# A change to a kernel

A Trainium2 kernel in raw Bass. Each change is traced through the code before it is run; then its result is given, and at the end why.

## The inputs

From the reference program:

~~~python
kernel_name = 'mk_flamingo_gated_d1_seqx_r2_a8a510'
~~~

The reference program's inputs, by name, type and shape:

~~~text
x: float32 [2, 2048, 512]
ctx_1024: float32 [2, 154, 512]
g_xattn: float32 [1]
g_ffn: float32 [1]
L0_ffn_gate_w: float32 [8, 512]
L0_ffn_expert_w: float32 [8, 512, 512]
~~~

## The kernel

This version passes the check below. Parts that the changes do not touch are left out, as marked.

~~~python
from contextlib import ExitStack
import concourse.bass as bass
from concourse import mybir
ALU = mybir.AluOpType
ACT = mybir.ActivationFunctionType
F32 = mybir.dt.float32
BF16 = mybir.dt.bfloat16
U32 = mybir.dt.uint32
AX = mybir.AxisListType
P = 128
BIG = 1e30
EPS = 1e-5
def flamingo_block(nc, x_d, ctx_d, gx_d, gf_d, gate_d, exp_d, out_d):
    B, T, C = x_d.shape
    S = ctx_d.shape[1]
    E = gate_d.shape[0]
    CH = C // P
    NT = B * T // P
    GT = 4
    NG = NT // GT
    GW = GT * P
    GB = NG // B
    SM = P
    SR = S - SM
    NB = 32
    LN = B * NB
    W = T // NB
    W1 = W + 1
    NS = S + NB - 1
    PAD = NB - 1
    ROWS = S + 2 * PAD
    CS = 16
    NC = -(-NS // CS)
    DR = 3
    RR = 4
    dist_d = nc.dram_tensor("dist_rows", (B, ROWS, T), F32, kind="Internal").ap()
    path_d = nc.dram_tensor("path_rows", (B, ROWS, T), BF16, kind="Internal").ap()
    with ExitStack() as ctx:
        def sb(name, shape, dt=F32):
            return ctx.enter_context(nc.sbuf_tensor(name, shape, dt))
        def sem(name):
            return ctx.enter_context(nc.semaphore(name))
        psum = ctx.enter_context(nc.psum_tensor("psum", [P, 8, 512], F32))
        x = sb("tokens", [P, NT, C])
        big = sb("big", [P, CH, B * T])
        xT = big
        expT = big[:, :, :].rearrange("p c n -> p (c n)").rearrange("p (e c d) -> p e c d", e=E, c=CH)
        prow = sb("prow", [P, 2 * B * T], BF16)
        bbrow = prow[0:1, :].bitcast(F32)
        pmain = prow[:, 0:B * T].rearrange("p (b t) -> p b t", b=B)
        prest = prow[:, B * T:2 * B * T].rearrange("p (b t) -> p b t", b=B)
# ... lines 52 to 64 left out
        ident = sb("ident", [P, P])
        ones = sb("ones", [1, P])
        am = sb("am", [P, B, C])
        ar = sb("ar", [SR, B, C])
        aT = sb("aT", [P, B, CH, S])
        aam = sb("aam", [P, B])
        aar = sb("aar", [SR, B])
        sm = sb("sm", [P, B, 3, C], BF16)
        srp = sb("srp", [SR, B, 3, C], BF16)
        srs = sb("srs", [3 * SR, B, C], BF16)
        eps = sb("eps", [P, 1])
        gates = sb("gates", [P, 2])
        tgates = sb("tgates", [P, 2])
        stage = sb("stage", [P, 2, GT, C])
        st6 = sb("st6", [P, NT, 6])
        mv = sb("mv", [P, NT, 2])
        std = sb("std", [P, NT])
        rstd = sb("rstd", [P, NT])
        bb = sb("bb", [P, NT])
        dsq = sb("dsq", [P, 2, GW])
        dst = sb("dst", [P, 2, GW])
        gw = sb("gw", [E, C])
        gwT = sb("gwT", [P, CH, E])
        sc = sb("sc", [P, 4, NT])
        logit, top, topi, topf, wts = (
            prow[:, 2 * k * NT * E:2 * (k + 1) * NT * E].bitcast(U32 if k == 2 else F32)
            .rearrange("p (t e) -> p t e", e=E) for k in range(5))
        iot = sb("iot", [P, E])
        wtmp = sb("wtmp", [P, 2, E])
        x2T = dsq[:, :, :].rearrange("p h (c n) -> p h c n", c=CH)
        s_x = [sem(f"x_in{g}") for g in range(NG)]
        s_ctx = sem("ctx_in")
        s_pad = sem("pads_out")
        s_const = sem("consts")
        s_pc = sem("pool_chain")
        s_vc = sem("dve_chain")
        s_ac = sem("act_chain")
        s_ctxv = sem("ctx_scaled")
        s_aTp = sem("ctx_transposed")
        s_aT = sem("ctxT_copied")
        s_rest = sem("rest_stacked")
        s_stat = sem("stats")
        s_std = sem("std")
# ... lines 108 to 135 left out
        s_e = sem("aligned")
        s_x1 = sem("x1")
        s_x1s = sem("x1_stats")
        s_ln = sem("ln2")
        s_ln2 = sem("ln2_std")
        s_xn2 = sem("xn2")
        s_t2 = sem("x2T_tr")
        s_t2c = sem("x2T_copied")
        s_lg = sem("logits")
        s_lgc = sem("logits_copied")
        s_gt = sem("gating")
        s_gte = sem("gating_exp")
        s_wts = sem("weights")
        s_yn = sem("yn")
        s_yt = sem("yt")
        s_yc = sem("yc")
        s_y = sem("y")
        s_ya = sem("y_added")
        s_out = [sem(f"out{i}") for i in range(2)]
        block = ctx.enter_context(nc.Block())
        x_v = x_d.rearrange("b (g k p) c -> (b g) p k c", k=GT, p=P)
        out_v = out_d.rearrange("b (t p) c -> (b t) p c", p=P)
        exp_v = exp_d.rearrange("e (k p) c -> e p k c", p=P)
        def skewed(tensor, b, s0, n):
            base = tensor[b, s0:s0 + n, (NB - 1) * W:NB * W]
            return bass.AP(base.tensor, base.offset, [[T - W, NB], [T, n], [1, W]])
        def tile_of(t):
            return x[:, bass.ds(t, 1), :].rearrange("p o c -> p (o c)")
        def column_of(a, t, j):
            return a[:, bass.ds(t, 1), j:j + 1].rearrange("p o c -> p (o c)")
        PATH_CHUNKS = [(148, 185), (111, 148), (74, 111), (37, 74), (0, 37)]
        @block.sync
        def _(sp):
            sp.dma_start(am[:, :, :], ctx_d[:, 0:SM, :].rearrange("b p c -> p b c")).then_inc(s_ctx, 16)
            sp.dma_start(ar[:, :, :], ctx_d[:, SM:S, :].rearrange("b p c -> p b c")).then_inc(s_ctx, 16)
            sp.dma_start(gates[:, 0:1], bass.AP(gx_d.tensor, gx_d.offset, [[0, P], [1, 1]])).then_inc(s_ctx, 16)
            sp.dma_start(gates[:, 1:2], bass.AP(gf_d.tensor, gf_d.offset, [[0, P], [1, 1]])).then_inc(s_ctx, 16)
            for g in range(NG):
                sp.dma_start(x[:, GT * g:GT * g + GT, :], x_v[g]).then_inc(s_x[g], 16)
            sp.dma_start(gw[:, :], gate_d).then_inc(s_gin, 16)
            sp.wait_ge(s_const, 4)
            for b in range(B):
# ... lines 178 to 218 left out
            with sp.Fori(0, NT // 2) as i:
                for h in range(2):
                    sp.wait_ge(s_ya, (2 * E) * i + E * (h + 1))
                    sp.dma_start(out_v[bass.ds(2 * i + h, 1), :, :].rearrange("o p c -> p (o c)"),
                                 x[:, bass.ds(2 * i + h, 1), :].rearrange("p o c -> p (o c)")).then_inc(s_out[h], 16)
            for h in range(2):
                sp.wait_ge(s_out[h], 16 * NT // 2)
        @block.gpsimd
        def _(pool):
            nc.gpsimd.memset(ident[:, :], 0.0).then_inc(s_pc, 1)
            nc.gpsimd.memset(ones[:, :], 1.0).then_inc(s_const, 1)
            nc.gpsimd.memset(bigtile[:, :], BIG).then_inc(s_const, 1)
            nc.gpsimd.iota(iot[:, :], [[1, E]], base=0, channel_multiplier=0,
                           allow_small_or_imprecise_dtypes=True).then_inc(s_const, 1)
            pool.wait_ge(s_pc, 1)
            nc.gpsimd.affine_select(out=ident[:, :], in_=ident[:, :], compare_op=ALU.not_equal, fill=1.0, base=0,
                                    pattern=[[-1, P]], channel_multiplier=1).then_inc(s_const, 1)
            pool.wait_ge(s_tr, CH * NG)
            for e in range(E):
                if e >= 2:
                    pool.wait_ge(s_wt, CH * (e - 1))
                pool.dma_start(stage[:, e % 2, :, :], exp_v[e]).then_inc(s_w[e % 2], 16)
            pool.wait_ge(s_ctxv, 2 + 5 * B * 2)
            for b in range(B):
                for j in range(3):
                    pool.dma_start(srs[j * SR:(j + 1) * SR, b, :], srp[:, b, j, :]).then_inc(s_rest, 16)
        @block.vector
        def _(v):
# ... lines 247 to 293 left out
            def copies(g):
                for c in range(0, CH, 2):
                    v.wait_ge(s_tr, CH * g + c + 1)
                    v.tensor_copy(xT[:, c, g * GW:(g + 1) * GW], psum[:, c % 2, :]).then_inc(s_trv, 1)
# ... lines 298 to 370 left out
            v.nop().then_inc(s_x1, 2)
            for g in range(NG):
                v.wait_ge(s_x[g], 32)
                with v.Fori(GT // 2 * g, GT // 2 * (g + 1)) as i:
                    for h in range(2):
                        t = 2 * i + h
                        v.wait_ge(s_e, t + 1)
                        v.scalar_tensor_tensor(tile_of(t), psum[:, h, :], tgates[:, 0:1], tile_of(t),
                                               ALU.mult, ALU.add).then_inc(s_x1, 1)
                        v.wait_ge(s_x1, t + 3)
                        v.bn_stats(st6[:, bass.ds(t, 1), :].rearrange("p o c -> p (o c)"),
                                   tile_of(t)).then_inc(s_x1s, 1)
            v.wait_ge(s_x1s, NT)
            ln = [0]
            def lnk(ins):
                ln[0] += 1
                ins.then_inc(s_ln, 1)
                v.wait_ge(s_ln, ln[0])
            me, mo = st6[:, :, 1], st6[:, :, 4]
            lnk(v.tensor_tensor(sc[:, 0, :], me, mo, ALU.add))
            lnk(v.tensor_scalar(mv[:, :, 0], sc[:, 0, :], 0.5, None, ALU.mult))
            lnk(v.tensor_tensor(sc[:, 1, :], me, mo, ALU.subtract))
            lnk(v.tensor_tensor(sc[:, 2, :], sc[:, 1, :], sc[:, 1, :], ALU.mult))
            lnk(v.tensor_tensor(sc[:, 3, :], st6[:, :, 2], st6[:, :, 5], ALU.add))
            lnk(v.tensor_scalar(sc[:, 3, :], sc[:, 3, :], 1.0 / C, None, ALU.mult))
            lnk(v.scalar_tensor_tensor(mv[:, :, 1], sc[:, 2, :], 0.25, sc[:, 3, :], ALU.mult, ALU.add))
            v.wait_ge(s_ln2, 1)
            lnk(v.reciprocal(rstd[:, :], std[:, :]))
            def normalise(t, h, done):
                v.tensor_scalar(stage[:, h, 0, :], tile_of(t), column_of(mv, t, 0), rstd[:, bass.ds(t, 1)],
                                ALU.subtract, ALU.mult).then_inc(done, 1)
            for h in range(2):
                normalise(h, h, s_xn2)
            with v.Fori(1, NT // 2) as i:
                for h in range(2):
                    v.wait_ge(s_t2, 2 * i + h - 1)
                    normalise(2 * i + h, h, s_xn2)
            v.wait_ge(s_lgc, NT + 2)
            for t in range(NT):
                v.max(top[:, t, :], logit[:, t, :]).then_inc(s_gt, 1)
            v.wait_ge(s_gt, NT)
            for t in range(NT):
                v.max_index(topi[:, t, :], top[:, t, :], logit[:, t, :]).then_inc(s_gt, 1)
            lnk(v.tensor_tensor(sc[:, 0, :], top[:, :, 1], top[:, :, 0], ALU.subtract))
            v.wait_ge(s_gt, 2 * NT)
            lnk(v.tensor_copy(topf[:, :, 0:2], topi[:, :, 0:2]))
            v.wait_ge(s_gte, 1)
            lnk(v.tensor_scalar(sc[:, 2, :], sc[:, 1, :], 1.0, None, ALU.add))
            lnk(v.reciprocal(sc[:, 3, :], sc[:, 2, :]))
            lnk(v.tensor_scalar(sc[:, 2, :], sc[:, 3, :], tgates[:, 1:2], None, ALU.mult))
            lnk(v.tensor_tensor(sc[:, 3, :], sc[:, 1, :], sc[:, 2, :], ALU.mult))
            for t in range(NT):
                v.tensor_scalar(wts[:, t, :], iot[:, :], topf[:, t, 0:1], sc[:, 2, t:t + 1], ALU.is_equal, ALU.mult)
                lnk(v.tensor_scalar(wtmp[:, t % 2, :], iot[:, :], topf[:, t, 1:2], sc[:, 3, t:t + 1],
                                    ALU.is_equal, ALU.mult))
                v.tensor_tensor(wts[:, t, :], wts[:, t, :], wtmp[:, t % 2, :], ALU.add).then_inc(s_wts, 1)
            v.wait_ge(s_wts, NT)
            for h in range(2):
                normalise(h, h, s_yn)
            def experts(i, more):
                for h in range(2):
                    if more:
                        v.wait_ge(s_yt, 2 * i + h + 1)
                        normalise(2 * i + h + 2, h, s_yn)
                for h in range(2):
                    t = 2 * i + h
                    for e in range(E):
                        v.wait_ge(s_y, t * E + e + 1)
                        if e:
                            v.wait_ge(s_ya, t * E + e)
                        v.scalar_tensor_tensor(tile_of(t), psum[:, 4 + e % 4, :], column_of(wts, t, e), tile_of(t),
                                               ALU.mult, ALU.add).then_inc(s_ya, 1)
            with v.Fori(0, NT // 2 - 1) as i:
                experts(i, True)
            experts(NT // 2 - 1, False)
        @block.scalar
        def _(act):
# ... lines 448 to 472 left out
            def copies(g):
                for c in range(1, CH, 2):
                    act.wait_ge(s_tr, CH * g + c + 1)
                    nc.scalar.copy(xT[:, c, g * GW:(g + 1) * GW], psum[:, c % 2, :]).then_inc(s_tra, 1)
                act.wait_ge(s_bbp, g + 1)
                nc.scalar.copy(bbrow[:, g * GW:(g + 1) * GW], psum[0:1, 4, :]).then_inc(s_bbr, 1)
# ... lines 479 to 509 left out
            act.wait_ge(s_ln, 7)
            nc.scalar.activation(std[:, :], mv[:, :, 1], ACT.Sqrt, bias=eps[:, 0:1]).then_inc(s_ln2, 1)
            act.nop().then_inc(s_lgc, 2)
            with act.Fori(0, NT // 2) as i:
                for h in range(2):
                    t = 2 * i + h
                    act.wait_ge(s_t2, t + 1)
                    nc.scalar.copy(x2T[:, h, :, :].rearrange("p c n -> p (c n)"), psum[:, h, :]).then_inc(s_t2c, 1)
                    act.wait_ge(s_lg, t + 1)
                    nc.scalar.copy(logit[:, bass.ds(t, 1), :].rearrange("p o c -> p (o c)"),
                                   psum[:, 2 + h, 0:E]).then_inc(s_lgc, 1)
            act.wait_ge(s_ln, 9)
            nc.scalar.activation(sc[:, 1, :], sc[:, 0, :], ACT.Exp).then_inc(s_gte, 1)
            with act.Fori(0, NT // 2) as i:
                for h in range(2):
                    t = 2 * i + h
                    act.wait_ge(s_yt, t + 1)
                    nc.scalar.copy(x2T[:, h, :, :].rearrange("p c n -> p (c n)"), psum[:, h, :]).then_inc(s_yc, 1)
        @block.tensor
        def _(pe):
            pe.wait_ge(s_const, 4)
# ... lines 531 to 599 left out
            for b in range(B):
                with pe.Fori(0, NT // 2 // B) as i:
                    for h in range(2):
                        t = (NT // B) * b + 2 * i + h
                        pe.wait_ge(s_x1, t + 1)
                        cols = bass.ds((2 * i + h) * P, P)
                        for j in range(3):
                            nc.tensor.matmul(psum[:, h, :], pmain[:, b, cols], sm[:, b, j, :],
                                             start=(j == 0), stop=False)
                        nc.tensor.matmul(psum[:, h, :], prest[0:3 * SR, b, cols], srs[:, b, :],
                                         start=False, stop=True).then_inc(s_e, 1)
            pe.wait_ge(s_x1, NT + 2)
            with pe.Fori(0, NT // 2) as i:
                for h in range(2):
                    t = 2 * i + h
                    pe.wait_ge(s_xn2, t + 1)
                    pe.wait_ge(s_lgc, t + 1)
                    for c in range(CH):
                        ins = nc.tensor.transpose(psum[:, h, c * P:(c + 1) * P], stage[:, h, 0, c * P:(c + 1) * P],
                                                  ident[:, :])
                    ins.then_inc(s_t2, 1)
                    pe.wait_ge(s_t2c, t + 1)
                    for c in range(CH):
                        ins = nc.tensor.matmul(psum[:, 2 + h, 0:E], x2T[:, h, c, :], gwT[:, c, :],
                                               start=(c == 0), stop=(c == CH - 1))
                    ins.then_inc(s_lg, 1)
            pe.wait_ge(s_lgc, NT + 2)
            def turn(t, h):
                pe.wait_ge(s_yn, t + 1)
                for c in range(CH):
                    ins = nc.tensor.transpose(psum[:, h, c * P:(c + 1) * P], stage[:, h, 0, c * P:(c + 1) * P],
                                              ident[:, :])
                ins.then_inc(s_yt, 1)
            turn(0, 0)
            turn(1, 1)
            pe.wait_ge(s_wts, NT)
            def experts(i, more, first=False):
                for h in range(2):
                    t = 2 * i + h
                    pe.wait_ge(s_yc, t + 1)
                    for e in range(E):
                        if not (first and h == 0 and e < 4):
                            pe.wait_ge(s_ya, t * E + e - 3)
                        for c in range(CH):
                            ins = nc.tensor.matmul(psum[:, 4 + e % 4, :], x2T[:, h, c, :], expT[:, e, c, :],
                                                   start=(c == 0), stop=(c == CH - 1))
                        ins.then_inc(s_y, 1)
                    if more:
                        turn(t + 2, h)
            experts(0, True, True)
            with pe.Fori(1, NT // 2 - 1) as i:
                experts(i, True)
            experts(NT // 2 - 1, False)
_INS = ['x', 'ctx_1024', 'g_xattn', 'g_ffn', 'L0_ffn_gate_w', 'L0_ffn_expert_w']
_OUTS = [((2, 2048, 512), 'float32')]
def kernel(**inputs):
# ... lines 656 to 661 left out
    for name in _INS:
        a = _np.ascontiguousarray(inputs[name])
        arrays[f"in_{name}_dram"] = a
        args.append(nc.dram_tensor(f"in_{name}_dram", a.shape, _mybir.dt.from_np(a.dtype), kind="ExternalInput").ap())
    for i, (shape, dtype) in enumerate(_OUTS):
        dt = _mybir.dt.from_np(_np.dtype(dtype))
        args.append(nc.dram_tensor(f"out_{i}_dram", shape, dt, kind="ExternalOutput").ap())
# ... lines 669 to 673 left out
~~~

## The check

Each version is built for the chip and then run in the instruction-level simulator with its race detector on. The run must end, and the outputs must be finite and agree with the reference within bounds. A version can fail by a data race, a semaphore race, a deadlock, NaN or inf, wrong values, a read of memory that it has not written, or a refusal by the build. The simulator fills memory that was never written with NaN and refuses most reads of bytes that still belong to an earlier tile. The race detector takes semaphore waits and drains, with what follows from them, as order. Queue order serves between TensorE's matmuls and transposes, except in the row-tile case below; on another engine it does not order a compute instruction's write after an earlier compute instruction's read, whatever the distance. It also counts as data races, when nothing orders them, two engines on one PSUM bank and 32-partition quadrant, reads included; two matmuls from different row tiles of one tiling mode into one bank and quadrant; and two Pool instructions in which different Q7 cores both read or both write the same 16 partitions, the cores being counted from each operand's start partition. A wait on an engine's compute instruction covers its earlier compute instructions. Most reads of SBUF or PSUM bytes last written under another tensor's name are refused, padding included.

## Change 1, to the kernel above

~~~diff
--- before.py
+++ after.py
@@ -6,6 +6,7 @@
 F32 = mybir.dt.float32
 BF16 = mybir.dt.bfloat16
 U32 = mybir.dt.uint32
+I32 = mybir.dt.int32
 AX = mybir.AxisListType
 P = 128
 BIG = 1e30
@@ -33,6 +34,14 @@
     NC = -(-NS // CS)
     DR = 3
     RR = 4
+    K = 2
+    TB = NT // B
+    KT = K * TB
+    JT = KT + E - 1
+    U3 = 3
+    assert JT % U3 == 0
+    slots_d = [nc.dram_tensor(f"slots_in{b}", (JT * P, C), F32, kind="Internal").ap() for b in range(B)]
+    slots_o = [nc.dram_tensor(f"slots_out{b}", (JT * P, C), F32, kind="Internal").ap() for b in range(B)]
     dist_d = nc.dram_tensor("dist_rows", (B, ROWS, T), F32, kind="Internal").ap()
     path_d = nc.dram_tensor("path_rows", (B, ROWS, T), BF16, kind="Internal").ap()
     with ExitStack() as ctx:
@@ -65,12 +74,12 @@
         ident = sb("ident", [P, P])
         ones = sb("ones", [1, P])
         am = sb("am", [P, B, C])
-        ar = sb("ar", [SR, B, C])
+        ar = sb("ar", [P, B, C])
         aT = sb("aT", [P, B, CH, S])
         aam = sb("aam", [P, B])
         aar = sb("aar", [SR, B])
         sm = sb("sm", [P, B, 3, C], BF16)
-        srp = sb("srp", [SR, B, 3, C], BF16)
+        srp = big[0:SR, CH - 1, B * T - B * 3 * C // 2:].bitcast(BF16).rearrange("p (b j c) -> p b j c", b=B, j=3)
         srs = sb("srs", [3 * SR, B, C], BF16)
         eps = sb("eps", [P, 1])
         gates = sb("gates", [P, 2])
@@ -81,17 +90,40 @@
         std = sb("std", [P, NT])
         rstd = sb("rstd", [P, NT])
         bb = sb("bb", [P, NT])
-        dsq = sb("dsq", [P, 2, GW])
-        dst = sb("dst", [P, 2, GW])
+        work = sb("work", [P, 4, GW])
+        dsq, dst, yout = work[:, 0:2, :], work[:, 2:4, :], work[:, 0:U3, :]
         gw = sb("gw", [E, C])
         gwT = sb("gwT", [P, CH, E])
         sc = sb("sc", [P, 4, NT])
-        logit, top, topi, topf, wts = (
-            prow[:, 2 * k * NT * E:2 * (k + 1) * NT * E].bitcast(U32 if k == 2 else F32)
-            .rearrange("p (t e) -> p t e", e=E) for k in range(5))
+        af, rf = (a[:, :, :].rearrange("p b c -> p (b c)") for a in (am, ar))
+        logit, top, topi, topf = (
+            rf[:, k * NT * E:(k + 1) * NT * E].bitcast(U32 if k == 2 else F32)
+            .rearrange("p (t e) -> p t e", e=E) for k in range(4))
+        N = E * KT
+        upto = af[:, 0:N]
+        place = af[:, N:2 * N]
+        more = af[:, 2 * N:2 * N + E * TB]
+        ntl = af[:, 2 * N + E * TB:2 * N + E * TB + E]
+        tend = sb("tend", [P, E])
+        tbeg = sb("tbeg", [P, E])
+        slotf = sb("slotf", [P, KT])
+        hot = sb("hot", [P, N], BF16)
+        owner = af[0:1, 3 * N:3 * N + 64]
+        whose = sb("whose", [1, JT, E])
+        owners = sb("owners", [1, B, JT], I32)
+        slot = sb("slot", [P, B, KT], U32)
+        earlier = sb("earlier", [P, P], BF16)
+        onesq = sb("onesq", [P, P], BF16)
+        keep = sb("keep", [P, N])
+        full = sb("full", [P, TB])
+        tiles = sb("tiles", [1, JT])
+        share = sb("share", [P, K, NT])
+        pf = prow[:, :].bitcast(F32)
+        xin = pf[:, 0:U3 * C].rearrange("p (h c) -> p h c", h=U3)
+        xinT = pf[:, U3 * C:2 * U3 * C].rearrange("p (h c n) -> p h c n", h=U3, c=CH)
+        zeros = sb("zeros", [P, C])
         iot = sb("iot", [P, E])
-        wtmp = sb("wtmp", [P, 2, E])
-        x2T = dsq[:, :, :].rearrange("p h (c n) -> p h c n", c=CH)
+        x2T = aT[:, :, :, :].rearrange("p b c s -> p (b c s)")[:, 0:2 * C].rearrange("p (h c n) -> p h c n", h=2, c=CH)
         s_x = [sem(f"x_in{g}") for g in range(NG)]
         s_ctx = sem("ctx_in")
         s_pad = sem("pads_out")
@@ -133,25 +165,35 @@
         s_pu = sem("path_u")
         s_po = sem("path_out")
         s_pi = sem("path_in")
+        s_zero = sem("slots_zeroed")
         s_e = sem("aligned")
         s_x1 = sem("x1")
-        s_x1s = sem("x1_stats")
-        s_ln = sem("ln2")
-        s_ln2 = sem("ln2_std")
-        s_xn2 = sem("xn2")
-        s_t2 = sem("x2T_tr")
-        s_t2c = sem("x2T_copied")
+        s_st = sem("x1_stats")
+        s_var = sem("x1_var")
+        s_sd2 = sem("x1_std")
+        s_xn2 = sem("x1_normalised")
+        s_t2 = sem("x1_transposed")
+        s_t2c = sem("x1T_copied")
         s_lg = sem("logits")
         s_lgc = sem("logits_copied")
         s_gt = sem("gating")
+        s_dif = sem("logit_differences")
         s_gte = sem("gating_exp")
-        s_wts = sem("weights")
-        s_yn = sem("yn")
-        s_yt = sem("yt")
-        s_yc = sem("yc")
-        s_y = sem("y")
-        s_ya = sem("y_added")
-        s_out = [sem(f"out{i}") for i in range(2)]
+        s_hot = sem("choices_marked")
+        s_cnt = sem("choices_counted")
+        s_slot = sem("slots")
+        s_own = sem("owners")
+        s_xr = sem("slot_rows")
+        s_sc = [sem(f"scattered{h}") for h in range(GT)]
+        s_xi = [sem(f"slots_loaded{h}") for h in range(U3)]
+        s_yt = sem("slots_transposed")
+        s_yc = sem("slotsT_copied")
+        s_y = sem("expert_out")
+        s_ye = sem("expert_out_copied")
+        s_ys = [sem(f"slots_stored{h}") for h in range(U3)]
+        s_ga = [sem(f"gathered{h}") for h in range(2)]
+        s_add = sem("added")
+        s_out = sem("out_stored")
         block = ctx.enter_context(nc.Block())
         x_v = x_d.rearrange("b (g k p) c -> (b g) p k c", k=GT, p=P)
         out_v = out_d.rearrange("b (t p) c -> (b t) p c", p=P)
@@ -163,17 +205,18 @@
             return x[:, bass.ds(t, 1), :].rearrange("p o c -> p (o c)")
         def column_of(a, t, j):
             return a[:, bass.ds(t, 1), j:j + 1].rearrange("p o c -> p (o c)")
+        CONSTS = 9
         PATH_CHUNKS = [(148, 185), (111, 148), (74, 111), (37, 74), (0, 37)]
         @block.sync
         def _(sp):
             sp.dma_start(am[:, :, :], ctx_d[:, 0:SM, :].rearrange("b p c -> p b c")).then_inc(s_ctx, 16)
-            sp.dma_start(ar[:, :, :], ctx_d[:, SM:S, :].rearrange("b p c -> p b c")).then_inc(s_ctx, 16)
+            sp.dma_start(ar[0:SR, :, :], ctx_d[:, SM:S, :].rearrange("b p c -> p b c")).then_inc(s_ctx, 16)
             sp.dma_start(gates[:, 0:1], bass.AP(gx_d.tensor, gx_d.offset, [[0, P], [1, 1]])).then_inc(s_ctx, 16)
             sp.dma_start(gates[:, 1:2], bass.AP(gf_d.tensor, gf_d.offset, [[0, P], [1, 1]])).then_inc(s_ctx, 16)
             for g in range(NG):
                 sp.dma_start(x[:, GT * g:GT * g + GT, :], x_v[g]).then_inc(s_x[g], 16)
             sp.dma_start(gw[:, :], gate_d).then_inc(s_gin, 16)
-            sp.wait_ge(s_const, 4)
+            sp.wait_ge(s_const, CONSTS)
             for b in range(B):
                 for r in (0, PAD + S):
                     for h in range(2):
@@ -216,32 +259,91 @@
                                  path_d[b, PAD + SM:PAD + S, :]).then_inc(s_pi, 16)
             for g in range(NG):
                 sp.dma_start(x[:, GT * g:GT * g + GT, :], x_v[g]).then_inc(s_x[g], 16)
-            with sp.Fori(0, NT // 2) as i:
-                for h in range(2):
-                    sp.wait_ge(s_ya, (2 * E) * i + E * (h + 1))
-                    sp.dma_start(out_v[bass.ds(2 * i + h, 1), :, :].rearrange("o p c -> p (o c)"),
-                                 x[:, bass.ds(2 * i + h, 1), :].rearrange("p o c -> p (o c)")).then_inc(s_out[h], 16)
-            for h in range(2):
-                sp.wait_ge(s_out[h], 16 * NT // 2)
+            def load(b, j, h, n):
+                sp.dma_start(xin[:, h, :], slots_d[b].rearrange("(j p) c -> p j c", p=P)[:, bass.ds(j, 1), :]
+                             .rearrange("p o c -> p (o c)")).then_inc(s_xi[h], 16)
+            def store(b, j, h, n):
+                sp.wait_ge(s_ye, n + 1)
+                sp.dma_start(slots_o[b].rearrange("(j p) c -> p j c", p=P)[:, bass.ds(j, 1), :]
+                             .rearrange("p o c -> p (o c)"), yout[:, h, :]).then_inc(s_ys[h], 16)
+            for b in range(B):
+                for h in range(GT):
+                    sp.wait_ge(s_sc[h], 16 * K * GB * (b + 1))
+                for h in range(U3):
+                    if b:
+                        sp.wait_ge(s_yt, JT * b - U3 + h + 1)
+                    else:
+                        sp.wait_ge(s_e, NT)
+                    load(b, h, h, 0)
+                with sp.Fori(0, JT // U3 - 1) as i:
+                    for h in range(U3):
+                        j = U3 * i + h
+                        sp.wait_ge(s_yt, JT * b + j + 1)
+                        load(b, j + U3, h, 0)
+                        store(b, j, h, JT * b + j)
+                for h in range(U3):
+                    store(b, JT - U3 + h, h, JT * b + JT - U3 + h)
+            for t in range(TB):
+                sp.wait_ge(s_add, K * (NT - TB + t + 1))
+                sp.dma_start(out_v[NT - TB + t], x[:, NT - TB + t, :]).then_inc(s_out, 16)
+            sp.wait_ge(s_out, 16 * NT)
         @block.gpsimd
         def _(pool):
             nc.gpsimd.memset(ident[:, :], 0.0).then_inc(s_pc, 1)
             nc.gpsimd.memset(ones[:, :], 1.0).then_inc(s_const, 1)
+            nc.gpsimd.memset(zeros[:, :], 0.0).then_inc(s_const, 1)
             nc.gpsimd.memset(bigtile[:, :], BIG).then_inc(s_const, 1)
             nc.gpsimd.iota(iot[:, :], [[1, E]], base=0, channel_multiplier=0,
                            allow_small_or_imprecise_dtypes=True).then_inc(s_const, 1)
-            pool.wait_ge(s_pc, 1)
+            nc.gpsimd.memset(onesq[:, :], 1.0).then_inc(s_pc, 1)
+            nc.gpsimd.iota(keep[:, :], [[0, E], [1, KT]], base=0, channel_multiplier=0,
+                           allow_small_or_imprecise_dtypes=True).then_inc(s_pc, 1)
+            nc.gpsimd.iota(full[:, :], [[P, TB]], base=0, channel_multiplier=0,
+                           allow_small_or_imprecise_dtypes=True).then_inc(s_const, 1)
+            nc.gpsimd.iota(tiles[:, :], [[1, JT]], base=0, channel_multiplier=0,
+                           allow_small_or_imprecise_dtypes=True).then_inc(s_const, 1)
+            pool.wait_ge(s_pc, 3)
+            nc.gpsimd.affine_select(out=earlier[:, :], in_=onesq[:, :], compare_op=ALU.is_gt, fill=0.0, base=0,
+                                    pattern=[[1, P]], channel_multiplier=-1).then_inc(s_const, 1)
+            nc.gpsimd.tensor_scalar(keep[:, :], keep[:, :], 1.0, None, ALU.min).then_inc(s_const, 1)
             nc.gpsimd.affine_select(out=ident[:, :], in_=ident[:, :], compare_op=ALU.not_equal, fill=1.0, base=0,
                                     pattern=[[-1, P]], channel_multiplier=1).then_inc(s_const, 1)
+            pool.wait_ge(s_ctxv, 2 + 5 * B * 2)
+            for b in range(B):
+                for j in range(3):
+                    pool.dma_start(srs[j * SR:(j + 1) * SR, b, :], srp[:, b, j, :]).then_inc(s_rest, 16)
             pool.wait_ge(s_tr, CH * NG)
             for e in range(E):
                 if e >= 2:
                     pool.wait_ge(s_wt, CH * (e - 1))
                 pool.dma_start(stage[:, e % 2, :, :], exp_v[e]).then_inc(s_w[e % 2], 16)
-            pool.wait_ge(s_ctxv, 2 + 5 * B * 2)
-            for b in range(B):
-                for j in range(3):
-                    pool.dma_start(srs[j * SR:(j + 1) * SR, b, :], srp[:, b, j, :]).then_inc(s_rest, 16)
+            for b in range(B):
+                zero = bass.AP(zeros[:, :].tensor, zeros[:, :].offset, [zeros[:, :].ap[0], [0, JT], [1, C]])
+                pool.dma_start(slots_d[b].rearrange("(j p) c -> p j c", p=P), zero).then_inc(s_zero, 16)
+            pool.wait_ge(s_zero, 16 * B)
+            for b in range(B):
+                pool.wait_ge(s_slot, b + 1)
+                for t in range(TB):
+                    pool.wait_ge(s_xr, b * TB + t + 1)
+                    for k in range(K):
+                        pool.indirect_dma_start(
+                            out=slots_d[b][:, :], in_=stage[:, 1, t % GT, :], in_offset=None,
+                            out_offset=bass.IndirectOffsetOnAxis(ap=slot[:, b, k * TB + t:k * TB + t + 1], axis=0),
+                        ).then_inc(s_sc[t % GT], 16)
+            for b in range(B):
+                for h in range(U3):
+                    pool.wait_ge(s_ys[h], 16 * (JT // U3) * (b + 1))
+                for t in range(TB):
+                    n = b * TB + t
+                    if n >= 2:
+                        pool.wait_ge(s_add, K * (n - 1))
+                    for k in range(K):
+                        pool.indirect_dma_start(
+                            out=stage[:, 0, K * (t % 2) + k, :], out_offset=None, in_=slots_o[b][:, :],
+                            in_offset=bass.IndirectOffsetOnAxis(ap=slot[:, b, k * TB + t:k * TB + t + 1], axis=0),
+                        ).then_inc(s_ga[t % 2], 16)
+                    if n >= 2 and n - 2 < NT - TB:
+                        pool.dma_start(out_v[n - 2], x[:, n - 2, :]).then_inc(s_out, 16)
         @block.vector
         def _(v):
             chain = [0]
@@ -368,81 +470,105 @@
                     v.wait_ge(s_pu, 2 * n + 1)
                 v.tensor_tensor_scan(etab[:, s, 0:W][:, ::-1], ntab[:, s, 1:W1][:, ::-1], urow[:, n % 2, :][:, ::-1],
                                      etab[:, s, W:W1], ALU.is_lt, ALU.max).then_inc(s_bk, 1)
-            v.nop().then_inc(s_x1, 2)
-            for g in range(NG):
-                v.wait_ge(s_x[g], 32)
-                with v.Fori(GT // 2 * g, GT // 2 * (g + 1)) as i:
-                    for h in range(2):
-                        t = 2 * i + h
-                        v.wait_ge(s_e, t + 1)
-                        v.scalar_tensor_tensor(tile_of(t), psum[:, h, :], tgates[:, 0:1], tile_of(t),
-                                               ALU.mult, ALU.add).then_inc(s_x1, 1)
-                        v.wait_ge(s_x1, t + 3)
-                        v.bn_stats(st6[:, bass.ds(t, 1), :].rearrange("p o c -> p (o c)"),
-                                   tile_of(t)).then_inc(s_x1s, 1)
-            v.wait_ge(s_x1s, NT)
             ln = [0]
             def lnk(ins):
                 ln[0] += 1
-                ins.then_inc(s_ln, 1)
-                v.wait_ge(s_ln, ln[0])
-            me, mo = st6[:, :, 1], st6[:, :, 4]
-            lnk(v.tensor_tensor(sc[:, 0, :], me, mo, ALU.add))
-            lnk(v.tensor_scalar(mv[:, :, 0], sc[:, 0, :], 0.5, None, ALU.mult))
-            lnk(v.tensor_tensor(sc[:, 1, :], me, mo, ALU.subtract))
-            lnk(v.tensor_tensor(sc[:, 2, :], sc[:, 1, :], sc[:, 1, :], ALU.mult))
-            lnk(v.tensor_tensor(sc[:, 3, :], st6[:, :, 2], st6[:, :, 5], ALU.add))
-            lnk(v.tensor_scalar(sc[:, 3, :], sc[:, 3, :], 1.0 / C, None, ALU.mult))
-            lnk(v.scalar_tensor_tensor(mv[:, :, 1], sc[:, 2, :], 0.25, sc[:, 3, :], ALU.mult, ALU.add))
-            v.wait_ge(s_ln2, 1)
-            lnk(v.reciprocal(rstd[:, :], std[:, :]))
-            def normalise(t, h, done):
-                v.tensor_scalar(stage[:, h, 0, :], tile_of(t), column_of(mv, t, 0), rstd[:, bass.ds(t, 1)],
-                                ALU.subtract, ALU.mult).then_inc(done, 1)
-            for h in range(2):
-                normalise(h, h, s_xn2)
-            with v.Fori(1, NT // 2) as i:
-                for h in range(2):
-                    v.wait_ge(s_t2, 2 * i + h - 1)
-                    normalise(2 * i + h, h, s_xn2)
-            v.wait_ge(s_lgc, NT + 2)
+                ins.then_inc(s_gt, 1)
+                v.wait_ge(s_gt, ln[0])
+            def tokens(g):
+                v.wait_ge(s_x[g], 32)
+                for k in range(GT):
+                    t = GT * g + k
+                    v.wait_ge(s_e, t + 1)
+                    v.scalar_tensor_tensor(x[:, t, :], psum[:, k, :], tgates[:, 0:1], x[:, t, :],
+                                           ALU.mult, ALU.add).then_inc(s_x1, 1)
+                for k in range(GT):
+                    t = GT * g + k
+                    v.wait_ge(s_x1, t + 1)
+                    v.bn_stats(st6[:, t, :], x[:, t, :]).then_inc(s_st, 1)
+                for k in range(GT):
+                    t = GT * g + k
+                    v.wait_ge(s_st, t + 1)
+                    v.bn_aggr(mv[:, t, :], st6[:, t, :]).then_inc(s_var, 1)
+            def normalise(t, to):
+                return v.tensor_scalar(to, x[:, t, :], mv[:, t, 0:1], rstd[:, t:t + 1], ALU.subtract, ALU.mult)
+            def norm2(g):
+                v.wait_ge(s_sd2, g + 1)
+                lnk(v.reciprocal(rstd[:, GT * g:GT * g + GT], std[:, GT * g:GT * g + GT]))
+                for k in range(GT):
+                    t = GT * g + k
+                    if g:
+                        v.wait_ge(s_t2, t - GT + 1)
+                    normalise(t, stage[:, 0, k, :]).then_inc(s_xn2, 1)
+            def spread(ap, dims):
+                return bass.AP(ap.tensor, ap.offset, [ap.ap[0]] + dims)
+            def gating(b):
+                ts = slice(b * TB, (b + 1) * TB)
+                v.wait_ge(s_lgc, (b + 1) * GB)
+                for t in range(b * TB, (b + 1) * TB):
+                    ins = v.max(top[:, t, :], logit[:, t, :])
+                lnk(ins)
+                v.tensor_tensor(sc[:, 0, ts], top[:, ts, 1], top[:, ts, 0], ALU.subtract).then_inc(s_dif, 1)
+                for t in range(b * TB, (b + 1) * TB):
+                    ins = v.max_index(topi[:, t, :], top[:, t, :], logit[:, t, :])
+                lnk(ins)
+                lnk(v.tensor_copy(topf[:, ts, 0:K], topi[:, ts, 0:K]))
+                f = topf[:, b * TB:b * TB + 1, 0:1]
+                v.tensor_tensor(hot[:, :].rearrange("p (e k t) -> p e k t", e=E, k=K),
+                                spread(f, [[0, E], [1, K], [8, TB]]), spread(iot[:, 0:1], [[1, E], [0, K], [0, TB]]),
+                                ALU.is_equal).then_inc(s_hot, 1)
+                v.wait_ge(s_cnt, b + 1)
+                before, total = psum[:, 7, 0:N], psum[:, 7, N:2 * N]
+                lnk(v.tensor_tensor_scan(upto, keep[:, :], total, 0.0, ALU.mult, ALU.add))
+                v.tensor_tensor(place, upto, total, ALU.subtract).then_inc(s_gt, 1)
+                ln[0] += 1
+                lnk(v.tensor_tensor(more.rearrange("p (e m) -> p e m", e=E),
+                                    spread(upto[:, KT - 1:KT], [[KT, E], [0, TB]]),
+                                    spread(full[:, 0:1], [[0, E], [1, TB]]), ALU.is_gt))
+                lnk(v.tensor_reduce(ntl, more.rearrange("p (e m) -> p e m", e=E), AX.X, ALU.add))
+                lnk(v.tensor_tensor_scan(tend[:, :], ntl, zeros[:, 0:E], 0.0, ALU.add, ALU.add))
+                lnk(v.tensor_tensor(tbeg[:, :], tend[:, :], ntl, ALU.subtract))
+                lnk(v.tensor_tensor(place, place, before, ALU.add))
+                lnk(v.scalar_tensor_tensor(place.rearrange("p (e n) -> p e n", e=E),
+                                           spread(tbeg[:, 0:1], [[1, E], [0, KT]]), float(P),
+                                           place.rearrange("p (e n) -> p e n", e=E), ALU.mult, ALU.add))
+                lnk(v.tensor_tensor(place, place, hot[:, :], ALU.mult))
+                lnk(v.tensor_reduce(slotf[:, :], place.rearrange("p (e n) -> p n e", e=E), AX.X, ALU.add))
+                v.tensor_copy(slot[:, b, :], slotf[:, :]).then_inc(s_slot, 1)
+                lnk(v.tensor_tensor(whose[:, :, :], spread(tiles[:, 0:1], [[1, JT], [0, E]]),
+                                    spread(tend[0:1, 0:1], [[0, JT], [1, E]]), ALU.is_ge))
+                lnk(v.tensor_reduce(owner[:, 0:JT], whose[:, :, :], AX.X, ALU.add))
+                v.tensor_scalar(owners[:, b, :], owner[:, 0:JT], float(E - 1), None, ALU.min).then_inc(s_own, 1)
+                v.wait_ge(s_gte, b + 1)
+                lnk(v.tensor_scalar(sc[:, 2, ts], sc[:, 1, ts], 1.0, None, ALU.add))
+                lnk(v.reciprocal(sc[:, 3, ts], sc[:, 2, ts]))
+                lnk(v.tensor_scalar(share[:, 0, ts], sc[:, 3, ts], tgates[:, 1:2], None, ALU.mult))
+                lnk(v.tensor_tensor(share[:, 1, ts], sc[:, 1, ts], share[:, 0, ts], ALU.mult))
+            def rows(t):
+                if t >= GT:
+                    v.wait_ge(s_sc[t % GT], 16 * K * (t // GT))
+                normalise(t, stage[:, 1, t % GT, :]).then_inc(s_xr, 1)
+            def combine(t):
+                n = t // TB * (TB // 2) + t % TB // 2 + 1
+                v.wait_ge(s_ga[t % 2], 16 * K * n)
+                for k in range(K):
+                    v.scalar_tensor_tensor(x[:, t, :], stage[:, 0, K * (t % 2) + k, :], share[:, k, t:t + 1],
+                                           x[:, t, :], ALU.mult, ALU.add).then_inc(s_add, 1)
+                    v.wait_ge(s_add, K * t + k + 1)
+            tokens(0)
+            for g in range(NG):
+                if g + 1 < NG:
+                    tokens(g + 1)
+                norm2(g)
+                if g >= GB:
+                    for k in range(GT):
+                        rows(GT * (g - GB) + k)
+                if g % GB == GB - 1:
+                    gating(g // GB)
+            for t in range(NT - TB, NT):
+                rows(t)
             for t in range(NT):
-                v.max(top[:, t, :], logit[:, t, :]).then_inc(s_gt, 1)
-            v.wait_ge(s_gt, NT)
-            for t in range(NT):
-                v.max_index(topi[:, t, :], top[:, t, :], logit[:, t, :]).then_inc(s_gt, 1)
-            lnk(v.tensor_tensor(sc[:, 0, :], top[:, :, 1], top[:, :, 0], ALU.subtract))
-            v.wait_ge(s_gt, 2 * NT)
-            lnk(v.tensor_copy(topf[:, :, 0:2], topi[:, :, 0:2]))
-            v.wait_ge(s_gte, 1)
-            lnk(v.tensor_scalar(sc[:, 2, :], sc[:, 1, :], 1.0, None, ALU.add))
-            lnk(v.reciprocal(sc[:, 3, :], sc[:, 2, :]))
-            lnk(v.tensor_scalar(sc[:, 2, :], sc[:, 3, :], tgates[:, 1:2], None, ALU.mult))
-            lnk(v.tensor_tensor(sc[:, 3, :], sc[:, 1, :], sc[:, 2, :], ALU.mult))
-            for t in range(NT):
-                v.tensor_scalar(wts[:, t, :], iot[:, :], topf[:, t, 0:1], sc[:, 2, t:t + 1], ALU.is_equal, ALU.mult)
-                lnk(v.tensor_scalar(wtmp[:, t % 2, :], iot[:, :], topf[:, t, 1:2], sc[:, 3, t:t + 1],
-                                    ALU.is_equal, ALU.mult))
-                v.tensor_tensor(wts[:, t, :], wts[:, t, :], wtmp[:, t % 2, :], ALU.add).then_inc(s_wts, 1)
-            v.wait_ge(s_wts, NT)
-            for h in range(2):
-                normalise(h, h, s_yn)
-            def experts(i, more):
-                for h in range(2):
-                    if more:
-                        v.wait_ge(s_yt, 2 * i + h + 1)
-                        normalise(2 * i + h + 2, h, s_yn)
-                for h in range(2):
-                    t = 2 * i + h
-                    for e in range(E):
-                        v.wait_ge(s_y, t * E + e + 1)
-                        if e:
-                            v.wait_ge(s_ya, t * E + e)
-                        v.scalar_tensor_tensor(tile_of(t), psum[:, 4 + e % 4, :], column_of(wts, t, e), tile_of(t),
-                                               ALU.mult, ALU.add).then_inc(s_ya, 1)
-            with v.Fori(0, NT // 2 - 1) as i:
-                experts(i, True)
-            experts(NT // 2 - 1, False)
+                combine(t)
         @block.scalar
         def _(act):
             act.wait_ge(s_ctx, 64)
@@ -471,6 +597,8 @@
                     nc.scalar.activation(am[:, 0, :], stage[:, g % 2, k, :],
                                          ACT.Square, accum_out=bb[:, GT * g + k:GT * g + k + 1]).then_inc(s_bb, 1)
             def copies(g):
+                if g == GB:
+                    act.wait_ge(s_rest, 16 * 3 * B)
                 for c in range(1, CH, 2):
                     act.wait_ge(s_tr, CH * g + c + 1)
                     nc.scalar.copy(xT[:, c, g * GW:(g + 1) * GW], psum[:, c % 2, :]).then_inc(s_tra, 1)
@@ -507,27 +635,52 @@
                 nc.scalar.copy(expT[:, n // CH, n % CH, :], psum[:, n % 2, :]).then_inc(s_wc, 1)
             act.wait_ge(s_wt, CH * E + 1)
             nc.scalar.copy(gwT[:, :, :], psum[:, 0, 0:CH * E].rearrange("p (c e) -> p c e", c=CH)).then_inc(s_wc, 1)
-            act.wait_ge(s_ln, 7)
-            nc.scalar.activation(std[:, :], mv[:, :, 1], ACT.Sqrt, bias=eps[:, 0:1]).then_inc(s_ln2, 1)
-            act.nop().then_inc(s_lgc, 2)
-            with act.Fori(0, NT // 2) as i:
-                for h in range(2):
-                    t = 2 * i + h
+            def roots2(g):
+                act.wait_ge(s_var, GT * (g + 1))
+                nc.scalar.activation(std[:, GT * g:GT * g + GT], mv[:, GT * g:GT * g + GT, 1], ACT.Sqrt,
+                                     bias=eps[:, 0:1]).then_inc(s_sd2, 1)
+            roots2(0)
+            for g in range(NG):
+                if g + 1 < NG and g % GB != GB - 1:
+                    roots2(g + 1)
+                for k in range(GT):
+                    t = GT * g + k
                     act.wait_ge(s_t2, t + 1)
-                    nc.scalar.copy(x2T[:, h, :, :].rearrange("p c n -> p (c n)"), psum[:, h, :]).then_inc(s_t2c, 1)
-                    act.wait_ge(s_lg, t + 1)
-                    nc.scalar.copy(logit[:, bass.ds(t, 1), :].rearrange("p o c -> p (o c)"),
-                                   psum[:, 2 + h, 0:E]).then_inc(s_lgc, 1)
-            act.wait_ge(s_ln, 9)
-            nc.scalar.activation(sc[:, 1, :], sc[:, 0, :], ACT.Exp).then_inc(s_gte, 1)
-            with act.Fori(0, NT // 2) as i:
-                for h in range(2):
-                    t = 2 * i + h
-                    act.wait_ge(s_yt, t + 1)
-                    nc.scalar.copy(x2T[:, h, :, :].rearrange("p c n -> p (c n)"), psum[:, h, :]).then_inc(s_yc, 1)
+                    nc.scalar.copy(x2T[:, t % 2, :, :].rearrange("p c n -> p (c n)"),
+                                   psum[:, 4 + t % 2, :]).then_inc(s_t2c, 1)
+                act.wait_ge(s_lg, GT * (g + 1))
+                nc.scalar.copy(logit[:, GT * g:GT * g + GT, :].rearrange("p t e -> p (t e)"),
+                               psum[:, 6, 0:GT * E]).then_inc(s_lgc, 1)
+                if g % GB == GB - 1:
+                    if g + 1 < NG:
+                        roots2(g + 1)
+                    act.wait_ge(s_dif, g // GB + 1)
+                    ts = slice(g // GB * TB, (g // GB + 1) * TB)
+                    nc.scalar.activation(sc[:, 1, ts], sc[:, 0, ts], ACT.Exp).then_inc(s_gte, 1)
+            def copy_in(n, h):
+                act.wait_ge(s_yt, n + 1)
+                nc.scalar.copy(xinT[:, h, :, :].rearrange("p c n -> p (c n)"), psum[:, h, :]).then_inc(s_yc, 1)
+            def copy_out(n, h, stored):
+                act.wait_ge(s_y, n + 1)
+                if stored is not None:
+                    act.wait_ge(s_ys[h], 16 * (stored))
+                nc.scalar.copy(yout[:, h, :], psum[:, 3 + h, :]).then_inc(s_ye, 1)
+            copy_in(0, 0)
+            for h in range(U3):
+                copy_in(h + 1, (h + 1) % U3)
+                copy_out(h, h, None)
+            with act.Fori(1, B * JT // U3 - 1) as i:
+                for h in range(U3):
+                    copy_in(U3 * i + h + 1, (h + 1) % U3)
+                    copy_out(U3 * i + h, h, i)
+            for h in range(U3):
+                i = B * JT // U3 - 1
+                if h < U3 - 1:
+                    copy_in(U3 * i + h + 1, h + 1)
+                copy_out(U3 * i + h, h, i)
         @block.tensor
         def _(pe):
-            pe.wait_ge(s_const, 4)
+            pe.wait_ge(s_const, CONSTS)
             pe.wait_ge(s_ctx, 64)
             for n in range(2 * B):
                 b, r = n % B, n // B
@@ -597,59 +750,84 @@
             pe.wait_ge(s_wc, CH * E + 1)
             pe.wait_ge(s_pi, 16 * 4 * B)
             pe.wait_ge(s_rest, 16 * 3 * B)
-            for b in range(B):
-                with pe.Fori(0, NT // 2 // B) as i:
-                    for h in range(2):
-                        t = (NT // B) * b + 2 * i + h
-                        pe.wait_ge(s_x1, t + 1)
-                        cols = bass.ds((2 * i + h) * P, P)
-                        for j in range(3):
-                            nc.tensor.matmul(psum[:, h, :], pmain[:, b, cols], sm[:, b, j, :],
-                                             start=(j == 0), stop=False)
-                        nc.tensor.matmul(psum[:, h, :], prest[0:3 * SR, b, cols], srs[:, b, :],
-                                         start=False, stop=True).then_inc(s_e, 1)
-            pe.wait_ge(s_x1, NT + 2)
-            with pe.Fori(0, NT // 2) as i:
-                for h in range(2):
-                    t = 2 * i + h
-                    pe.wait_ge(s_xn2, t + 1)
-                    pe.wait_ge(s_lgc, t + 1)
-                    for c in range(CH):
-                        ins = nc.tensor.transpose(psum[:, h, c * P:(c + 1) * P], stage[:, h, 0, c * P:(c + 1) * P],
-                                                  ident[:, :])
-                    ins.then_inc(s_t2, 1)
-                    pe.wait_ge(s_t2c, t + 1)
-                    for c in range(CH):
-                        ins = nc.tensor.matmul(psum[:, 2 + h, 0:E], x2T[:, h, c, :], gwT[:, c, :],
-                                               start=(c == 0), stop=(c == CH - 1))
-                    ins.then_inc(s_lg, 1)
-            pe.wait_ge(s_lgc, NT + 2)
-            def turn(t, h):
-                pe.wait_ge(s_yn, t + 1)
+            def align(g):
+                b = g // GB
+                for k in range(GT):
+                    t = GT * g + k
+                    if g:
+                        pe.wait_ge(s_x1, t - GT + 1)
+                    cols = slice((t % TB) * P, (t % TB + 1) * P)
+                    for j in range(3):
+                        nc.tensor.matmul(psum[:, k, :], pmain[:, b, cols], sm[:, b, j, :],
+                                         start=(j == 0), stop=False)
+                    nc.tensor.matmul(psum[:, k, :], prest[0:3 * SR, b, cols], srs[:, b, :],
+                                     start=False, stop=True).then_inc(s_e, 1)
+            def turn2(t):
+                pe.wait_ge(s_xn2, t + 1)
+                if t >= 2:
+                    pe.wait_ge(s_t2c, t - 1)
                 for c in range(CH):
-                    ins = nc.tensor.transpose(psum[:, h, c * P:(c + 1) * P], stage[:, h, 0, c * P:(c + 1) * P],
-                                              ident[:, :])
+                    ins = nc.tensor.transpose(psum[:, 4 + t % 2, c * P:(c + 1) * P],
+                                              stage[:, 0, t % GT, c * P:(c + 1) * P], ident[:, :])
+                ins.then_inc(s_t2, 1)
+            def logits(t):
+                pe.wait_ge(s_t2c, t + 1)
+                if t % GT == 0 and t:
+                    pe.wait_ge(s_lgc, t // GT)
+                for c in range(CH):
+                    ins = nc.tensor.matmul(psum[:, 6, t % GT * E:(t % GT + 1) * E], x2T[:, t % 2, c, :],
+                                           gwT[:, c, :], start=(c == 0), stop=(c == CH - 1))
+                ins.then_inc(s_lg, 1)
+            def count(b):
+                pe.wait_ge(s_hot, b + 1)
+                nc.tensor.matmul(psum[:, 7, 0:N], earlier[:, :], hot[:, :], start=True, stop=True)
+                nc.tensor.matmul(psum[:, 7, N:2 * N], onesq[:, :], hot[:, :], start=True, stop=True).then_inc(s_cnt, 1)
+            align(0)
+            for g in range(NG):
+                if g + 1 < NG:
+                    align(g + 1)
+                for k in range(GT):
+                    t = GT * g + k
+                    turn2(t)
+                    if k:
+                        logits(t - 1)
+                logits(GT * g + GT - 1)
+                if g % GB == GB - 1:
+                    count(g // GB)
+            def turn(n, h, loads):
+                pe.wait_ge(s_xi[h], 16 * loads)
+                for c in range(CH):
+                    ins = nc.tensor.transpose(psum[:, h, c * P:(c + 1) * P], xin[:, h, c * P:(c + 1) * P], ident[:, :])
                 ins.then_inc(s_yt, 1)
-            turn(0, 0)
-            turn(1, 1)
-            pe.wait_ge(s_wts, NT)
-            def experts(i, more, first=False):
-                for h in range(2):
-                    t = 2 * i + h
-                    pe.wait_ge(s_yc, t + 1)
-                    for e in range(E):
-                        if not (first and h == 0 and e < 4):
-                            pe.wait_ge(s_ya, t * E + e - 3)
-                        for c in range(CH):
-                            ins = nc.tensor.matmul(psum[:, 4 + e % 4, :], x2T[:, h, c, :], expT[:, e, c, :],
-                                                   start=(c == 0), stop=(c == CH - 1))
-                        ins.then_inc(s_y, 1)
-                    if more:
-                        turn(t + 2, h)
-            experts(0, True, True)
-            with pe.Fori(1, NT // 2 - 1) as i:
-                experts(i, True)
-            experts(NT // 2 - 1, False)
+            def expert(n, h, copied, own):
+                pe.wait_ge(s_yc, n + 1)
+                if copied is not None:
+                    pe.wait_ge(s_ye, copied + 1)
+                for c in range(CH):
+                    ins = nc.tensor.matmul(psum[:, 3 + h, :], xinT[:, h, c, :],
+                                           expT[:, bass.ds(own, 1), c, :].rearrange("p o d -> p (o d)"),
+                                           start=(c == 0), stop=(c == CH - 1))
+                ins.then_inc(s_y, 1)
+            def owned(n):
+                return pe.value_load(owners[:, :, :].rearrange("o b j -> o (b j)")[:, bass.ds(n, 1)],
+                                     min_val=0, max_val=E - 1)
+            pe.wait_ge(s_own, B)
+            turn(0, 0, 1)
+            own = [owned(h) for h in range(U3)]
+            for h in range(U3):
+                turn(h + 1, (h + 1) % U3, 1 + (h + 1) // U3)
+                expert(h, h, None, own[h])
+            with pe.Fori(1, B * JT // U3 - 1) as i:
+                own = [owned(U3 * i + h) for h in range(U3)]
+                for h in range(U3):
+                    turn(U3 * i + h + 1, (h + 1) % U3, i + 1 + (h + 1) // U3)
+                    expert(U3 * i + h, h, U3 * (i - 1) + h, own[h])
+            i = B * JT // U3 - 1
+            own = [owned(U3 * i + h) for h in range(U3)]
+            for h in range(U3):
+                if h < U3 - 1:
+                    turn(U3 * i + h + 1, h + 1, i + 1)
+                expert(U3 * i + h, h, U3 * (i - 1) + h, own[h])
 _INS = ['x', 'ctx_1024', 'g_xattn', 'g_ffn', 'L0_ffn_gate_w', 'L0_ffn_expert_w']
 _OUTS = [((2, 2048, 512), 'float32')]
 def kernel(**inputs):
~~~

### Trace

1. Hunks in order.
- I32; K=2, TB=16, KT=32, JT=39, U3=3 (E is 8, fixed by `v.max` and the stride 8 in `spread`; 39 % 3 = 0); DRAM `slots_in{b}`, `slots_out{b}`.
- `ar` becomes P rows; `srp` moves into `big`; `dsq`/`dst` become halves of `work`, with `yout` over them; gating tables move to `am`/`ar`, `x2T` to `aT`, `xin`/`xinT` to `prow`.
- New small tensors and semaphores; CONSTS=9.
- Sync: slot loads and stores, late output tiles. Pool: constants, early `srs` DMA, zero fill, scatters, gathers, early outputs.
- Vector: group pipeline, gating with slot numbers, `rows`, `combine`. Scalar: `s_rest` wait, `roots2`, copies. Tensor: `align`, `turn2`, `logits`, `count`, then experts by loaded owner.

2. Sizes. NS=185 gives S=154, SR=26. `aT` has 1232 floats and `x2T` takes 1024. `am` has 1024: upto 0:256, place 256:512, more 512:640, ntl 640:648, owner 768:832. `ar` is filled exactly by four tables of 256. `xin` and `xinT` take 3072 of 4096 floats. New tensors add about 6.6 KB per partition (zeros 2048, whose 1248, keep 1024, hot 512, the rest small); `srp` gives back 6144 and `wtmp` 64. Growth is near 0.4 KB. The full total cannot be formed.

3. Does 9 match? Increments to `s_const`: ones, zeros, bigtile, iot, full, tiles, earlier, keep, ident: nine. `s_pc`: ident memset, onesq, keep iota: three, and `pool.wait_ge(s_pc, 3)` stands before all three readers, which also answers the cross-core hazard on Pool.

4. Can `srp` be overwritten early? It covers `big` chunk c=3, columns 2560:4096, i.e. xT groups 5 to 7. Odd c is copied by Scalar, which at g=4 waits `s_rest` 96, all six DMAs. These wait `s_ctxv` 22, and the DMA block now precedes `s_tr`. If context scaling follows the copies there would be a cycle; those lines are left out. The bytes keep the name `big`.

5. `ar` with 128 rows: only 0:26 are loaded by DMA. A hidden `ar[:, b, :]` would now name 128 rows. The transposes, squares and products are left out, so this stays open as a risk.

6. Alignment pipeline. `align(0)` waits on `s_wc`, `s_pi`, `s_rest`. `align(g+1)` tile t waits `s_x1` t-3, so bank k has been read. Vector runs tokens(g+1) before norm2(g); Tensor runs align(g+1) before turn2(g). Scalar's roots2(g+1) needs `s_var` 4(g+2), available before norm2(g). At g=3 Scalar copies logits, does roots2(4) (tokens(4) is already done), then waits `s_dif` 1; Vector is in gating(0), having got `s_lgc` 4; Tensor waits `s_hot` 1 in count(0). No cycle. At g=7 there is no next group.

7. Transpose banks 4/5: turn2(t) waits `s_t2c` t-1, so copy t-2 is over. `x2T[t%2]` is rewritten after `s_t2` t+1, and logits(t-2) is issued before turn2(t), matmuls completing in order. Bank 6 holds 32 columns per group; each start clears bits but not data, as the Trainium skill's PSUM page has it, and earlier tiles are complete. Rewriting waits `s_lgc` t//4.

8. Counting. `earlier[p,j]` is 1 when j > p, so `before` is the count of lower partitions. Bank 7 takes 256+256 columns; the second start leaves the first data. Scan: keep is 0 at each expert's first column, so `upto` is an inclusive sum per expert. It takes one PSUM operand, which is legal. `place = upto - total` increments `s_gt` with `ln` raised by hand, and the next `lnk` wait covers both. `more` tests upto > 128m, m=0..15; an expert gets at most 2048 tokens, thus 16 tiles. 4096 choices make at most 32+7=39 tiles, equal to JT. Slots are below 4992, exact in fp32, and distinct. `owner` counts tend <= j, clipped at 7 for unused tiles.

9. Is `hot` rewritten while Tensor reads it? gating(1) follows gating(0), which waited `s_cnt` 1. Bank 7's readers in gating(0) end under `lnk` before `s_hot` 2. `slotf`, `tend` and `owner` are rewritten only after later `lnk` waits that cover their readers. Exp's `sc[:,1]` is read after `s_gte`.

10. Scatter. Zero fill completes by `s_zero` 32. rows(t) writes `stage[:,1,t%4]` after `s_sc` 32·(t//4), every increment issued so far on that semaphore; rows(16) waits 128, so the sync wait of 128 for b=0 cannot be met by batch-1 DMAs. rows(0) at g=4 follows the weight transposes through `s_wc`. Two scatters in flight touch disjoint rows; whether the detector works by actual rows for an indirect write is not known from the code.

11. Experts. First loads wait `s_e` 32, so `pmain`/`prest` are finished. n = 39b+j and h = n%3 in both batches. Middle trip i=13, h=0: turn(40, 1, 14); slot 1 loads so far are 13 plus the b=1 one, 14. b=1 loads wait `s_yt` 37, 38, 39, the last uses of each slot. Last: i=25, turns 76 and 77 with 26 loads; 78 tiles in all. Bank h is retransposed after expert(n-2) waited `s_yc`; banks 3 to 5 wait `s_ye` n-2. `xinT` reuse is covered by Scalar's preceding `s_y` wait. `yout` waits `s_ys` 16·i. Sync's load j+3 then store j matches Tensor's turn j+1 then expert j, so nothing circles.

12. Owner read: `s_own` 2 precedes every `value_load`; index 0..77 lies in [1,78]. `expT` is 8·4·512=16384, exactly `big`, written before `s_wc` 33. Only the owner is dynamic, bounded 0..7.

13. Gather and combine. Pool waits `s_ys` 208 or 416; a batch-1 store increment needs Scalar's wait of 208 at i=13, so 208 is unambiguous. Buffer t%2 is refilled after `s_add` 2(n-1), i.e. tiles through n-2. V's count at t=16 is 8+0+1=9, correct. Combine's second step waits on its first. Rows 0..15 leave by Pool at n=2..17, rows 16..31 by Sync; `s_out` reaches 512. Every row of `slots_out` is stored, padding included: zeros through a matmul, finite.

14. `bn_aggr` replaces the hand formula and is waited by `s_var`; weights are 1/(1+e) times the gate and e times that, as before. `x` is rewritten in combine only after rows read it, through `s_xr`, scatter, load and gather.

15. Weighing: no fault on printed lines. Residual risks are hidden uses of `ar` with full rows, the place of context scaling, and treatment of overlapping indirect writes. The riskiest new access is the dynamic expert read of `expT` with reused `prow`; `sp.wait_ge(s_e, NT)` and `pe.wait_ge(s_own, B)` close it. The forecast is a pass.

Verdict before the run: it passes the check (chance of passing: 79 in 100).

### Result

The version deadlocked.

~~~text
DeadlockException: Deadlock detected!
simulate(): machine quiescent with 16 timeline(s) still parked — deadlock:
  Core 0: ACT waits for PE, PE waits for SP, SP waits for ACT.
  The program has branches, so an instruction said to be still to come may never run.
  Core 0: ACT is stuck at I-5418 (TensorCopy, kernel.py:662): slots_transposed (Sem179) is 39 and must be >= 40. PE I-6678 (Matmult, kernel.py:800) adds 1 on each pass of its loop, and PE is stuck in that loop at I-6757; 4 more instructions would add to it.
  Core 0: PE is stuck at I-6757 (Matmult, kernel.py:800): slots_loaded0 (Sem176) is 208 and must be >= 224. SP I-258 (DMACopy, kernel.py:263) would add 16, but
~~~

## Trying a fix

ACT waits for `s_yt` 40 in `copy_in(39, 0)`; PE waits for `s_xi[0]` 224 in `turn(39, 0, 14)`, with 13 loads of slot 0 counted. The text is cut before SP's wait. SP's order supplies it: batch 0 ends with `store` of tiles 36 to 38, and only then does batch 1 load tile 39. Store 38 waits `s_ye` 39. ACT issues `copy_out(38)` after `copy_in(39)`, and PE runs `turn(39)` before `expert(38)`. So load 39 waits for a store that waits for load 39. The change's last `for h in range(U3):` with `store(b, ...)`, inside the batch loop, sets it off. A repair must issue batch 1's first loads before those stores, as inside a batch. Mending SP alone keeps the one-tile lead of PE and ACT. The final batch has no next tile.

~~~diff
--- before.py
+++ after.py
@@ -276,4 +276,7 @@
                         sp.wait_ge(s_e, NT)
                     load(b, h, h, 0)
+                if b:
+                    for h in range(U3):
+                        store(b - 1, JT - U3 + h, h, JT * b - U3 + h)
                 with sp.Fori(0, JT // U3 - 1) as i:
                     for h in range(U3):
@@ -282,6 +285,6 @@
                         load(b, j + U3, h, 0)
                         store(b, j, h, JT * b + j)
-                for h in range(U3):
-                    store(b, JT - U3 + h, h, JT * b + JT - U3 + h)
+            for h in range(U3):
+                store(B - 1, JT - U3 + h, h, JT * B - U3 + h)
             for t in range(TB):
                 sp.wait_ge(s_add, K * (NT - TB + t + 1))
~~~

Loads 39 to 41 need `s_yt` 37 to 39 and batch 1's scatters; none needs stores 36 to 38. ACT's `copy_out` of 36 to 38 needs `s_ys` 192, from stores 33 to 35, already issued. Stores 36 to 38 then raise `s_ys` to 208 before tiles 39 to 41 reuse `yout`. Counts per slot stay 26 and no space is added. The main risk is a later fault in gather, combine or the values, which the deadlock hid; a pass is likelier. Chance of passing: 85 in 100.

The patched version stopped with an error in the simulator.

~~~text
RuntimeError: Attempt to update semaphore #189 out_stored but it's being used by a software dma
~~~

### A second try, on top of the first

The run shows the first fault gone: output tiles come only after the expert loop, and the new message names `out_stored`, the semaphore of their stores. Two issuers add to it. Pool, a software DMA queue, stores tiles 0 to 15 at n 2 to 17 with `then_inc(s_out, 16)`. SP, a hardware one, stores tiles 16 to 31 with the same `s_out`. SP's first such store needs `s_add` 34, which follows gather 16; Pool's stores of tiles 14 and 15 come after gathers 16 and 17. The two sets can so overlap. The change split the output over two queues and gave both one semaphore; before, only SP stored. A repair can give each issuer its own count and have SP await both. In the other printed lines, each new DMA semaphore (`s_zero`, `s_sc`, `s_ga`, `s_xi`, `s_ys`) has a single issuer.

~~~diff
--- before.py
+++ after.py
@@ -195,4 +195,5 @@
         s_add = sem("added")
         s_out = sem("out_stored")
+        s_late = sem("late_out_stored")
         block = ctx.enter_context(nc.Block())
         x_v = x_d.rearrange("b (g k p) c -> (b g) p k c", k=GT, p=P)
@@ -289,6 +290,7 @@
             for t in range(TB):
                 sp.wait_ge(s_add, K * (NT - TB + t + 1))
-                sp.dma_start(out_v[NT - TB + t], x[:, NT - TB + t, :]).then_inc(s_out, 16)
-            sp.wait_ge(s_out, 16 * NT)
+                sp.dma_start(out_v[NT - TB + t], x[:, NT - TB + t, :]).then_inc(s_late, 16)
+            sp.wait_ge(s_late, 16 * TB)
+            sp.wait_ge(s_out, 16 * (NT - TB))
         @block.gpsimd
         def _(pool):
~~~

Pool alone now raises `s_out`, by 16 stores to 256, and SP alone raises `s_late`, by 16 stores to 256. SP's two final waits ask for exactly these totals, so the kernel still ends after every store. One semaphore more brings the highest printed number from 189 to 190 or so, under 256. No order between other instructions changes. What remains is a fault in values or a race in the last tiles, since the run had already reached the output; a pass is likely. Chance of passing: 88 in 100.

The patched version passed the check.

The runs confirm both causes: the first patch cleared the deadlock, and the second passed with separate counts (the patched version was not run on a chip). The first removes the circle. The second removes the shared semaphore that the simulator refused; the wait for 512 already counted all 32 output stores, so no early end of the kernel was shown. The first try's "must issue batch 1's first loads before those stores" is too strict: only load 39 has to stand before store 38. Given up: stores 36 and 37, which need none of batch 1's loads, now wait behind batch 1's scatters and loads 39 to 41; they could stand before batch 1's waits on `s_sc`. "output tiles come only after the expert loop" is false: Pool's tiles 0 to 13 need only batch 0's stores. Those include store 38, so reaching any output store still shows the circle gone.

## Why change 1 failed

The rule comes from the code and the message: each engine's program stops at an unmet wait, so an instruction must not stand behind a wait that can be met only after that instruction has run. Before the change Sync loaded nothing in the expert loop; it only stored finished output. A chip would hang as well (not run); the Trainium skill's page "Debugging Trainium Hangs" lists unsatisfiable semaphore waits as a cause.

The second fault's rule comes from the simulator's refusal: while a software DMA uses a semaphore, another kind of issuer may not add to it. Before the change Sync alone raised the output semaphores. The Trainium skill's page "DMA: Bandwidth & Descriptors" likewise advises dedicating one semaphore to DMA; what a chip makes of the mixed count was not run.

The trace in hindsight. Step 11 went wrong. It said "Sync's load j+3 then store j matches Tensor's turn j+1 then expert j, so nothing circles". That holds inside Sync's loop, where three loads run ahead. It was carried over the batch boundary, where the tail stores have no load in front of them.

The step checked `turn(40, 1, 14)` and counted 14 loads for slot 1 with "the b=1 one" among them. It asked whether the count was right, not whether Sync could reach that load. One tile earlier, at i=12, h=2, the same listing of the queues shows the circle. Its remark that b=1 loads wait `s_yt` 37, 38, 39 is correct but shows only that the slots are free.

Step 13 missed the second fault. It found that `s_out` reaches 512, which is the right sum, with rows 0 to 15 leaving by Pool and 16 to 31 by Sync, but did not ask whether the two may share a semaphore. Step 15 repeated both errors by finding no fault on the printed lines. The load, tile and wait totals recount correctly, and the patched version keeps the loads and tiles.

To carry over. When consumers run as one pipeline over n across batches, with turn n+1 ahead of expert n, while the loader still works batch by batch, trace the boundary trip on every queue. Check that the next batch's first load stands before the store that needs the old batch's last result. When a transfer is split between Pool and Sync, give each its own semaphore, and check who adds as well as the sum.
